# A change to a kernel

A Trainium2 kernel in raw Bass. Each change is traced through the code before it is run; then its result is given, and at the end why.

## The inputs

From the reference program:

~~~python
kernel_name = 'mk_flamingo_gated_d1_seqx_r2_28b499'
~~~

The reference program's inputs, by name, type and shape:

~~~text
x: float32 [8, 512, 512]
ctx_768: float32 [8, 77, 384]
mask_BxS2_bf1: bool [8, 77]
g_xattn: float32 [1]
g_ffn: float32 [1]
L0_xattn_g_norm: float32 [512]
L0_xattn_null_kv: float32 [2, 64]
L0_xattn_Wq: float32 [512, 1024]
L0_xattn_Wkv: float32 [384, 2048]
L0_xattn_Wout: float32 [1024, 512]
L0_xattn_g_out: float32 [512]
L0_ffn_W: float32 [8, 512, 512]
L0_ffn_b: float32 [8, 512]
L0_ffn_logits: float32 [8]
L0_ffn_u: float32 [8]
~~~

## The kernel

This version passes the check below. Parts that the changes do not touch are left out, as marked.

~~~python
from contextlib import ExitStack
import concourse.bass as bass
from concourse import mybir
F32 = mybir.dt.float32
F32R = mybir.dt.float32r
U32 = mybir.dt.uint32
U8 = mybir.dt.uint8
ALU = mybir.AluOpType
ACT = mybir.ActivationFunctionType
AX = mybir.AxisListType
P = 128
EPS = 1e-5
MASKED = 3.0e38
DH = 64
def flamingo_program(nc, x, ctx_t, mask, g_xattn, g_ffn, g_norm, null_kv, w_q, w_kv, w_out, g_out,
                     ffn_w, ffn_b, ffn_logits, ffn_u, out):
    B, N, D = x.shape
    C, BJ = ctx_t.shape
    J = BJ // B
    JN = J + 1
    INNER = w_q.shape[1]
    E = ffn_w.shape[0]
    TT = N // P
    DC = D // P
    CC = C // P
    NU = INNER // P
    HALF = NU // 2
    W2 = 2 * JN
    JH = BJ // 2
    VT = (BJ + P - 1) // P
# ... lines 31 to 34 left out
    def sb(name, shape, dt=F32):
        return stack.enter_context(nc.sbuf_tensor(name, shape, dt))
    def sem(name):
        return stack.enter_context(nc.semaphore(name))
    k_dram = nc.dram_tensor("k_dram", (2, INNER, BJ), F32, kind="Internal").ap()
    v_dram = nc.dram_tensor("v_dram", (BJ, INNER), F32, kind="Internal").ap()
    with stack:
        ps = stack.enter_context(nc.psum_tensor("ps", [P, 8, 512], F32))
        SCORE, WORK = 4, 5
        wq_hi = sb("wq_hi", [P, DC, INNER], F32R)
        wq_lo = sb("wq_lo", [P, DC, INNER], F32R)
        xt_hi = sb("xt_hi", [P, 2, DC, N], F32R)
        xt_lo = sb("xt_lo", [P, 2, DC, N], F32R)
        k_bd = sb("k_bd", [P, 2, NU, W2], F32R)
        v_sb = sb("v_sb", [JN, INNER])
        xin = sb("xin", [P, TT, D])
        stage = sb("stage", [P, 3, 1024])
# ... lines 52 to 60 left out
        route = sb("route", [1, 10, 8])
        route_i = sb("route_i", [1, 8], U32)
        x_stat = sb("x_stat", [P, TT, 6])
        x_mv = sb("x_mv", [P, TT, 2])
        x_var = sb("x_var", [P, TT])
        x_rstd = sb("x_rstd", [P, TT])
        y_stat = sb("y_stat", [P, TT, 6])
        y_mv = sb("y_mv", [P, TT, 2])
        y_var = sb("y_var", [P, TT])
        y_rstd = sb("y_rstd", [P, TT])
        z_stat = sb("z_stat", [P, TT, 6])
        z_mv = sb("z_mv", [P, TT, 2])
        z_var = sb("z_var", [P, TT])
        z_rstd = sb("z_rstd", [P, TT])
        z_nmr = sb("z_nmr", [P, TT])
        s_top = sb("s_top", [P, 2 * TT])
        s_sum = sb("s_sum", [P, 2 * TT])
        s_rcp = sb("s_rcp", [P, 2 * TT])
        early = ExitStack()
        with early:
            def esb(name, shape, dt=F32):
                return early.enter_context(nc.sbuf_tensor(name, shape, dt))
            wkv_hi = esb("wkv_hi", [P, 2, CC, INNER], F32R)
            wkv_lo = esb("wkv_lo", [P, 2, CC, INNER], F32R)
            ctx_in = esb("ctx_in", [P, CC, BJ])
            k_st = esb("k_st", [P, 3, 2, BJ], F32R)
            v_st = esb("v_st", [P, 2, INNER])
            ctx_hi = esb("ctx_hi", [P, CC, BJ], F32R)
            ctx_lo = esb("ctx_lo", [P, CC, BJ], F32R)
        wo_hi = sb("wo_hi", [P, NU, D], F32R)
        wo_lo = sb("wo_lo", [P, NU, D], F32R)
        wf_hi = sb("wf_hi", [P, DC, D], F32R)
        wf_lo = sb("wf_lo", [P, DC, D], F32R)
        q_hi = sb("q_hi", [P, N], F32R)
        q_lo = sb("q_lo", [P, N], F32R)
        prob = sb("prob", [P, 2, 2 * TT, JN])
        p_t = sb("p_t", [JN, 2, N])
        o_hi = sb("o_hi", [P, N], F32R)
        o_lo = sb("o_lo", [P, N], F32R)
        zn = sb("zn", [P, 2, D])
        row = sb("row", [P, TT, D])
        zt_hi = sb("zt_hi", [P, 2, DC, P], F32R)
        zt_lo = sb("zt_lo", [P, 2, DC, P], F32R)
        x_res = sb("x_res", [P, TT, D])
        mask_u8 = sb("mask_u8", [P, B * J], U8)
        s_ctx_in = [sem(f"s_ctx_in{c}") for c in range(CC)]
        s_gn_in = sem("s_gn_in")
        s_const_in = sem("s_const_in")
# ... lines 109 to 132 left out
        s_k_hi = sem("s_k_hi")
        s_k_lo = sem("s_k_lo")
        s_v_mm = sem("s_v_mm")
        s_v_act = sem("s_v_act")
        s_v_dve = sem("s_v_dve")
        s_kz = sem("s_kz")
        s_null_hi = sem("s_null_hi")
# ... lines 140 to 163 left out
        s_o_lo = sem("s_o_lo")
        s_xt_lo = sem("s_xt_lo")
        s_x_bn = sem("s_x_bn")
        s_x_mv = sem("s_x_mv")
# ... lines 168 to 174 left out
        s_z_mv = sem("s_z_mv")
        s_z_var = sem("s_z_var")
        s_z_nmr = sem("s_z_nmr")
        s_zt_lo = sem("s_zt_lo")
        s_res = sem("s_res")
        s_sub = sem("s_sub")
        s_prob = sem("s_prob")
        s_x_rstd = sem("s_x_rstd")
        s_xn = sem("s_xn")
        s_y_rstd = sem("s_y_rstd")
        s_z_rstd = sem("s_z_rstd")
        s_x1b = sem("s_x1b")
        chunks = [w_kv[c * P:(c + 1) * P, h * INNER:(h + 1) * INNER] for h in range(2) for c in range(CC)]
        chunks += [w_q[c * P:(c + 1) * P, :] for c in range(DC)]
        chunks += [w_out[2 * c * P:2 * (c + 1) * P, :].rearrange("(a p) d -> p a d", p=P) for c in range(NU // 2)]
        W_K, W_V, W_Q, W_O = 0, CC, 2 * CC, 2 * CC + DC
        W_F = W_O + NU // 2
        W_END = W_F + DC // 2
        def stage_of(n):
            s = stage[:, n % 3, :]
            return s if n < W_O else s.rearrange("p (a d) -> p a d", a=2)
        def parts_of(n):
            if n < W_Q:
                return wkv_hi[:, n // CC, n % CC, :], wkv_lo[:, n // CC, n % CC, :], None
            if n < W_O:
                c = n - W_Q
                return wq_hi[:, c, :], wq_lo[:, c, :], gn[:, c:c + 1]
            if n < W_F:
                c = 2 * (n - W_O)
                return wo_hi[:, c:c + 2, :], wo_lo[:, c:c + 2, :], None
            c = 2 * (n - W_F)
            return wf_hi[:, c:c + 2, :], wf_lo[:, c:c + 2, :], tanh_g[:, 1:2]
        EARLY_V = 2
        KEY_SPLITS = {7: CC + 2, 9: W_Q, 12: W_Q + 1}
        RING_SPLITS = {0: W_Q + 2, 3: W_Q + 3}
        def value_rows(n):
            return n // 2, min(P, BJ - n // 2 * P)
        def when(engine, semaphore, count):
            if not isinstance(count, int) or count > 0:
                engine.wait_ge(semaphore, count)
        def splits_in(b, u):
            if isinstance(b, int) and b == 0:
                return {1: [W_O], 3: [W_O + 1], 4: [W_O + 2], 5: [W_O + 3], 6: [W_F], 7: [W_F + 1]}.get(u, [])
            return []
        def run(engine, slot):
            for u in range(NU):
                slot(0, u)
            with engine.Fori(1, B - 1) as b:
                for u in range(NU):
                    slot(b, u)
            for u in range(NU):
                slot(B - 1, u)
            for u in range(3):
                slot(B, u)
        def has(b):
            if isinstance(b, int):
                return b < B, b + 1 < B, 0 < b < B
            return True, True, True
        def unit_back(b, u, lag):
            there = not isinstance(b, int) or 0 <= NU * b + u - lag < NU * B
            return there, (u - lag) % NU
        X_STATS_A, X_STATS_B = {0: [0], 1: [2]}, {0: [1], 1: [3]}
        X_NORM_A, X_NORM_B = {1: [0], 2: [2, 3]}, {1: [1]}
        X_TURN_5, X_TURN_7 = {1: [0], 3: [3]}, {1: [1], 2: [2]}
        ring = [("v", n) for n in range(4)] + [("x", 0), ("v", 4), ("x", 1), ("v", 5), ("x", 2), ("x", 3)]
        V_LATE = {0: (6, 7), 1: (8, 9)}
        assert 2 * VT == 10
        psum_scores = ps[:, SCORE, 0:2 * W2].rearrange("p (g j) -> p g j", j=JN)
        block = stack.enter_context(nc.Block())
        @block.sync
        def _(sp):
            def load_stage(n, src):
                if n >= 3:
                    sp.wait_ge(s_w_lo, n - 2)
                sp.dma_start(stage_of(n), src).then_inc(s_stage_in[n % 3], 16)
            def load_keys(b, h):
                for part in range(2):
                    for e in range(2):
                        src = k_dram[part, h * HALF * P:(h + 1) * HALF * P, bass.ds(b * J, J)]
                        src = src.rearrange("(u e d) j -> e d u j", u=HALF, e=2)[e]
                        dst = k_bd[DH * e:DH * (e + 1), part, h * HALF:(h + 1) * HALF, JN * e:JN * e + J]
                        sp.dma_start(dst.bitcast(F32), src).then_inc(s_k_in[h], 16)
            def load_values(b, h):
                cols = slice(h * HALF * P, (h + 1) * HALF * P)
                sp.dma_start(v_sb[0:J, cols], v_dram[bass.ds(b * J, J), cols]).then_inc(s_v_in[h], 16)
            def load_x(b, t):
                sp.dma_start(xin[:, t, :], x_tok[bass.ds(b * N + t * P, P), :]).then_inc(s_x_in[t], 16)
            for c in range(CC):
                sp.dma_start(ctx_in[:, c, :], ctx_t[c * P:(c + 1) * P, :]).then_inc(s_ctx_in[c], 16)
                load_stage(c, chunks[c])
            sp.dma_start(gn[:], g_norm).then_inc(s_gn_in, 16)
            for n in range(CC, W_Q):
                load_stage(n, chunks[n])
            for t in range(TT):
                load_x(0, t)
            for c in range(NU):
                sp.wait_ge(s_k_lo, 2 * (c + 1))
                for part in range(2):
                    sp.dma_start(k_dram[part, c * P:(c + 1) * P, :], k_st[:, c % 3, part, :].bitcast(F32))\
                        .then_inc(s_k_out[c % 3], 16)
                if c in (0, 1, 2, 5):
                    n = W_Q + min(c, 3)
                    load_stage(n, chunks[n])
            def store_values(m):
                rows = min(P, BJ - m * P)
                sp.wait_ge(s_v_act, m + 1)
                sp.wait_ge(s_v_dve, m + 1)
                sp.dma_start(v_dram[m * P:m * P + rows, :], v_st[0:rows, m % 2, :]).then_inc(s_v_out[m % 2], 16)
            store_values(0)
            store_values(1)
            sp.wait_ge(s_kz, 2)
            for i in range(3):
                sp.wait_ge(s_k_out[i], 32 * ((NU + 2 - i) // 3))
            load_keys(0, 0)
            sp.wait_ge(s_v_out[0], 16)
            for h in range(2):
                load_values(0, h)
            store_values(2)
            for t in range(TT):
                sp.wait_ge(s_xt_mm, t + 1)
                load_x(1, t)
            load_stage(W_O, chunks[W_O])
            load_keys(0, 1)
            store_values(3)
            load_stage(W_O + 1, chunks[W_O + 1])
            store_values(4)
            sp.wait_ge(s_expert, 1)
            expert = sp.value_load(route_i[0:1, 0:1], min_val=0, max_val=E - 1)
            sp.dma_start(bias[:], ffn_b[bass.ds(expert, 1), :].partition_broadcast(P)
                         .rearrange("p a d -> p (a d)")).then_inc(s_bias_in, 16)
            load_stage(W_O + 2, chunks[W_O + 2])
            load_stage(W_O + 3, chunks[W_O + 3])
            for c in range(DC // 2):
                src = ffn_w[bass.ds(expert, 1), 2 * c * P:2 * (c + 1) * P, :]
                load_stage(W_F + c, src.rearrange("a (c p) d -> p (a c) d", p=P))
            sp.wait_ge(s_v_out[0], 16 * ((VT + 1) // 2))
            sp.wait_ge(s_v_out[1], 16 * (VT // 2))
            def batch(b):
                cur, nxt, _ = has(b)
                prev = not (isinstance(b, int) and b == 0)
                if cur and prev:
                    when(sp, s_pv_mm, NU * b)
                    load_values(b, 1)
                if nxt:
# ... lines 319 to 342 left out
            batch(B - 1)
            batch(B)
            sp.wait_ge(s_out, 16 * TT * B)
        @block.tensor
        def _(pe):
            def three(out_ap, terms, first, last):
                mm = None
                for n, (a_hi, a_lo, b_hi, b_lo) in enumerate(terms):
                    pe.matmul(out_ap, a_hi, b_hi, start=(first and n == 0), stop=False)
                    pe.matmul(out_ap, a_lo, b_hi, start=False, stop=False)
                    mm = pe.matmul(out_ap, a_hi, b_lo, start=False, stop=(last and n == len(terms) - 1))
                return mm
            def turn_x(b, t, bank):
                pe.wait_ge(s_ident, 2)
                when(pe, s_xn, TT * b + t + 1)
                for c in range(DC):
                    mm = pe.transpose(ps[:, bank, c * P:(c + 1) * P], xin[:, t, c * P:(c + 1) * P], ident[:])
                mm.then_inc(s_xt_mm, 1)
            def keys(j, chunks_of_k):
                c, h = j // 2, j % 2
                cols, toks = slice(c * P, (c + 1) * P), slice(h * JH, (h + 1) * JH)
                return three(ps[:, (j + 2) % 8, 0:JH],
                             [(wkv_hi[:, 0, k, cols], wkv_lo[:, 0, k, cols], ctx_hi[:, k, toks], ctx_lo[:, k, toks])
                              for k in chunks_of_k], chunks_of_k[0] == 0, chunks_of_k[-1] == CC - 1)
            def values(n, bank):
                m, rows = value_rows(n)
                toks, cols = slice(m * P, m * P + rows), slice(n % 2 * 512, (n % 2 + 1) * 512)
                three(ps[0:rows, bank, :],
                      [(ctx_hi[:, k, toks], ctx_lo[:, k, toks], wkv_hi[:, 1, k, cols], wkv_lo[:, 1, k, cols])
                       for k in range(CC)], True, True).then_inc(s_v_mm, 1)
            for k in range(CC):
                pe.wait_ge(s_ctx_lo, k + 1)
                pe.wait_ge(s_w_lo, k + 1)
                for j in range(8):
                    mm = keys(j, [k])
                    if k == CC - 1:
                        mm.then_inc(s_k_mm, 1)
            for j in range(8, 2 * NU):
                pe.wait_ge(s_k_lo, j - 7)
                keys(j, list(range(CC))).then_inc(s_k_mm, 1)
            pe.wait_ge(s_w_lo, 2 * CC)
            for i, (kind, n) in enumerate(ring):
                if i < 8:
                    pe.wait_ge(s_k_lo, 9 + i)
                else:
                    before, n_before = ring[i - 8]
                    if before == "x":
                        pe.wait_ge(s_xt_lo, n_before + 1)
                    else:
                        pe.wait_ge((s_v_act, s_v_dve)[n_before % 2], n_before // 2 + 1)
                if kind == "x":
                    turn_x(0, n, (i + 2) % 8)
                    continue
                values(n, (i + 2) % 8)
            pe.wait_ge(s_v_act, 3)
            pe.wait_ge(s_v_dve, 3)
            pe.wait_ge(s_w_lo, W_O)
            def scores(b, u, half):
                for tt in range(2):
                    toks = slice((2 * half + tt) * P, (2 * half + tt + 1) * P)
                    mm = three(ps[:, SCORE, tt * W2:(tt + 1) * W2],
                               [(q_hi[:, toks], q_lo[:, toks], k_bd[:, 0, u, :], k_bd[:, 1, u, :])], True, True)
                mm.then_inc(s_s_mm, 1)
            def turn_z(b, t, bank):
                when(pe, s_zn, TT * (b - 1) + t + 1)
                for c in range(DC):
                    mm = pe.transpose(ps[:, bank, c * P:(c + 1) * P], zn[:, t % 2, c * P:(c + 1) * P], ident[:])
                mm.then_inc(s_zt_mm, 1)
            def feed_forward(b, t, bank):
                when(pe, s_zt_lo, TT * (b - 1) + t + 1)
                i = t % 2
                three(ps[:, bank, :], [(zt_hi[:, i, c, :], zt_lo[:, i, c, :], wf_hi[:, c, :], wf_lo[:, c, :])
                                       for c in range(DC)], True, True).then_inc(s_f_mm, 1)
            def slot(b, u):
                cur, nxt, prev = has(b)
                g = b * NU + u
                pv, vu = unit_back(b, u, 2)
                yv, yu = unit_back(b, u, 3)
                if cur:
                    if nxt and u in (2, 4):
                        when(pe, s_xt_lo, TT * (b + 1) + {2: 1, 4: 4}[u])
                    if prev and u in (6, 7):
                        when(pe, s_zt_lo, TT * (b - 1) + u - 4)
                    if u == 0:
                        when(pe, s_xt_lo, TT * (b + 1))
                    par = b % 2
                    cols = slice(u * P, (u + 1) * P)
                    three(ps[:, WORK, :], [(wq_hi[:, c, cols], wq_lo[:, c, cols], xt_hi[:, par, c, :], xt_lo[:, par, c, :])
                                           for c in range(DC)], True, True).then_inc(s_q_mm, 1)
                late = V_LATE.get(u, ()) if isinstance(b, int) and b == 0 else ()
                if late:
                    values(late[0], late[0] - 6)
                if pv:
                    when(pe, s_masked, 2 * g if cur else 2 * NU * B)
                    if not cur:
                        when(pe, s_o_lo, g - 2)
                    when(pe, s_prob, g - 1)
                    for e in range(2):
                        for t in range(TT):
                            mm = pe.transpose(ps[0:JN, WORK + 1 + e, t * P:(t + 1) * P],
                                              prob[:, u % 2, 2 * t + e, :], ident[:])
                        mm.then_inc(s_pt_mm, 1)
                if yv:
                    when(pe, s_o_lo, g - 2)
                    if yu % 2 == 0 and not (isinstance(b, int) and b > 1):
                        pe.wait_ge(s_w_lo, W_O + yu // 2 + 1)
                    for t in range(TT):
                        if yu == 0 and not (isinstance(b, int) and b == 0):
                            when(pe, s_y, TT * (b - 1) + t + 1)
                        toks = slice(t * P, (t + 1) * P)
                        three(ps[:, t, :], [(o_hi[:, toks], o_lo[:, toks], wo_hi[:, yu, :], wo_lo[:, yu, :])],
                              yu == 0, yu == NU - 1).then_inc(s_y_mm, 1)
                if cur:
                    if u % HALF == 0:
                        when(pe, s_k_in[u // HALF], 64 * (b + 1))
                        if isinstance(b, int) and b == 0:
                            pe.wait_ge(s_null, 1)
                    if u < 2 and not pv:
                        when(pe, s_masked, 2 * g)
                    when(pe, s_q_lo, g + 1)
                    for t in X_TURN_5.get(u, []) if nxt else []:
                        turn_x(b + 1, t, WORK)
                    if prev and u >= 5:
                        turn_z(b, u - 4, WORK)
                    scores(b, u, 0)
                if pv:
                    when(pe, s_pt, 2 * (g - 1))
                    if vu % HALF == 0:
                        vb = b if u >= 2 else b - 1
                        when(pe, s_v_in[vu // HALF], 16 * (vb + 1))
                        if isinstance(b, int) and b == 0:
                            pe.wait_ge(s_null_v, 16)
                    for e in range(2):
                        cols = slice(vu * P + e * DH, vu * P + (e + 1) * DH)
                        mm = pe.matmul(ps[DH * e:DH * (e + 1), WORK + 1, :], v_sb[:, cols], p_t[:, e, :],
                                       start=True, stop=True)
                    mm.then_inc(s_pv_mm, 1)
                if late:
                    values(late[1], late[1] - 6)
                for t in X_TURN_7.get(u, []) if nxt else []:
                    turn_x(b + 1, t, WORK + 2)
                if prev and u == 4:
                    turn_z(b, 0, WORK + 2)
                if prev and u >= 5:
                    if u == 5 and not (isinstance(b, int) and b > 1):
                        pe.wait_ge(s_w_lo, W_END)
                    feed_forward(b, u - 5, WORK + 2)
                    if u == 7:
                        when(pe, s_o_lo, g - 1)
                        feed_forward(b, 3, WORK + 1)
                if cur:
                    when(pe, s_masked, 2 * g + 1)
                    scores(b, u, 1)
            run(pe, slot)
            turn_z(B, 0, SCORE)
            for t in range(TT):
                if 0 < t < TT - 1:
                    turn_z(B, t + 1, SCORE + t + 1)
                pe.wait_ge(s_y, TT * (B - 1) + t + 1)
                feed_forward(B, t, t)
                if t == 0:
                    turn_z(B, 1, SCORE + 1)
        @block.scalar
        def _(act):
            def split_hi(n):
                hi, _, factor = parts_of(n)
                act.wait_ge(s_stage_in[n % 3], 16 * (n // 3 + 1))
                if n == W_Q:
                    act.wait_ge(s_gn_in, 16)
                if factor is None:
                    act.activation(hi, stage_of(n), ACT.Copy).then_inc(s_w_hi, 1)
                else:
                    act.activation(hi, stage_of(n), ACT.Copy, scale=factor).then_inc(s_w_hi, 1)
            def x_hi(b, t, bank):
                when(act, s_xt_mm, TT * b + t + 1)
                act.activation(xt_hi[:, b % 2, :, t * P:(t + 1) * P],
                               ps[:, bank, :].rearrange("p (c n) -> p c n", c=DC), ACT.Copy).then_inc(s_xt_hi, 1)
            act.dma_start(route[:, 0, :], ffn_logits.rearrange("(a e) -> a e", a=1)).then_inc(s_route_in, 16)
            act.dma_start(route[:, 1, :], ffn_u.rearrange("(a e) -> a e", a=1)).then_inc(s_route_in, 16)
            for c in range(CC):
                act.wait_ge(s_ctx_in[c], 16)
                act.activation(ctx_hi[:, c, :], ctx_in[:, c, :], ACT.Copy).then_inc(s_ctx_hi, 1)
                split_hi(c)
            def values_left(n, bank):
                m, rows = value_rows(n)
                if m >= 2:
                    act.wait_ge(s_v_out[m % 2], 16 * (m // 2))
                act.wait_ge(s_v_mm, n + 1)
                act.activation(v_st[0:rows, m % 2, 0:512], ps[0:rows, bank, :], ACT.Copy).then_inc(s_v_act, 1)
            act.wait_ge(s_route_in, 32)
            act.activation(route[:, 2, :], route[:, 1, :], ACT.Ln).then_inc(s_ra, 1)
# ... lines 534 to 541 left out
            act.activation(tanh_g[:], gates[:], ACT.Tanh).then_inc(s_tanh, 1)
            for n in range(CC, CC + EARLY_V):
                split_hi(n)
            for j in range(2 * NU):
# ... lines 546 to 549 left out
                act.activation(k_st[:, c % 3, 0, h * JH:(h + 1) * JH], ps[:, (j + 2) % 8, 0:JH], ACT.Copy,
                               scale=DH ** -0.5).then_inc(s_k_hi, 1)
                if j in KEY_SPLITS:
                    split_hi(KEY_SPLITS[j])
            for i, (kind, n) in enumerate(ring):
                if kind == "x":
                    x_hi(0, n, (i + 2) % 8)
                elif n % 2 == 0:
                    values_left(n, (i + 2) % 8)
                if i in RING_SPLITS:
                    split_hi(RING_SPLITS[i])
            act.wait_ge(s_kz, 2)
            act.wait_ge(s_null_in, 32)
# ... lines 563 to 566 left out
            def y_out(b, t):
                when(act, s_y_mm, TT * (b * NU - 1) + t + 1)
                act.activation(row[:, t, :], ps[:, t, :], ACT.Copy).then_inc(s_y, 1)
            def norm_z(b, t):
                when(act, s_z_nmr, TT * (b - 1) + t + 1)
                act.activation(zn[:, t % 2, :], row[:, t, :], ACT.Identity, bias=z_nmr[:, t:t + 1],
                               scale=z_rstd[:, t:t + 1]).then_inc(s_zn, 1)
            def z_hi(b, t, bank):
                when(act, s_zt_mm, TT * (b - 1) + t + 1)
                if t >= 2:
                    when(act, s_f_mm, TT * (b - 1) + t - 1)
                act.activation(zt_hi[:, t % 2, :, :], ps[:, bank, :].rearrange("p (c n) -> p c n", c=DC),
                               ACT.Copy).then_inc(s_zt_hi, 1)
            def slot(b, u):
                cur, nxt, prev = has(b)
                g = b * NU + u
                sv, _ = unit_back(b, u, 1)
                pv, _ = unit_back(b, u, 2)
                if prev and u >= 5:
                    norm_z(b, u - 4)
                if cur:
                    when(act, s_s_mm, 2 * g)
                    when(act, s_q_mm, g + 1)
                    act.activation(q_hi[:], ps[:, WORK, :], ACT.Copy).then_inc(s_q_hi, 1)
                if sv:
                    when(act, s_sub, g)
                    i = (u - 1) % 2
                    act.activation(prob[:, i, :, :], prob[:, i, :, :], ACT.Exp).then_inc(s_exp, 1)
                if isinstance(b, int) and b == 0 and u in V_LATE:
                    values_left(V_LATE[u][0], V_LATE[u][0] - 6)
                if pv:
                    when(act, s_pv_mm, g - 2)
                    for e in range(2):
                        when(act, s_pt_mm, 2 * (g - 2) + e + 1)
                        act.activation(p_t[:, e, :], ps[0:JN, WORK + 1 + e, :], ACT.Copy).then_inc(s_pt, 1)
                if prev and u == 4:
                    norm_z(b, 0)
                if prev and u == 2:
                    when(act, s_res_in, 16 * b)
                    for t in range(3):
                        y_out(b, t)
                for t in X_TURN_5.get(u, []) if nxt else []:
                    x_hi(b + 1, t, WORK)
                if prev and u >= 5:
                    z_hi(b, u - 4, WORK)
                if pv:
                    when(act, s_y_mm, TT * (g - 2))
                    when(act, s_pv_mm, g - 1)
                    act.activation(o_hi[:], ps[:, WORK + 1, :], ACT.Copy).then_inc(s_o_hi, 1)
                for t in X_TURN_7.get(u, []) if nxt else []:
                    x_hi(b + 1, t, WORK + 2)
                if prev and u == 4:
                    z_hi(b, 0, WORK + 2)
                if prev and u == 2:
                    y_out(b, 3)
                for n in splits_in(b, u):
                    if n == W_O:
                        act.wait_ge(s_v_mm, 2 * VT)
                    split_hi(n)
            run(act, slot)
            when(act, s_res_in, 16 * B)
            for t in range(TT):
                y_out(B, t)
            for t in range(TT):
                norm_z(B, t)
                z_hi(B, t, SCORE + t)
        @block.vector
        def _(dve):
            def split_lo(n):
                hi, lo, factor = parts_of(n)
                dve.wait_ge(s_w_hi, n + 1)
                if factor is None:
                    dve.tensor_tensor(lo, stage_of(n), hi.bitcast(F32), ALU.subtract).then_inc(s_w_lo, 1)
                else:
                    dve.scalar_tensor_tensor(out=lo, in0=stage_of(n), scalar=factor, in1=hi.bitcast(F32),
                                             op0=ALU.mult, op1=ALU.subtract).then_inc(s_w_lo, 1)
            def after(semaphore, count):
                if not isinstance(count, int):
                    count = dve.snap(dve.to_reg(count))
                    dve.wait_ge(s_ctx_lo, 1)
                dve.wait_ge(semaphore, count)
            def x_stats(b, t):
                dve.wait_ge(s_x_in[t], 16 * (b + 1))
                dve.bn_stats(x_stat[:, t, :], xin[:, t, :]).then_inc(s_x_bn, 1)
                after(s_x_bn, TT * b + t + 1)
                dve.bn_aggr(x_mv[:, t, :], x_stat[:, t, :]).then_inc(s_x_mv, 1)
                dve.wait_ge(s_x_mv, TT * b + t + 1)
                dve.tensor_scalar(x_var[:, t:t + 1], x_mv[:, t, 1:2], 1.0 + EPS, EPS * EPS,
                                  ALU.mult, ALU.add).then_inc(s_x_var, 1)
            def x_norm(b, t):
                when(dve, s_x_rstd, TT * b + t + 1)
                dve.tensor_scalar(xin[:, t, :], xin[:, t, :], x_mv[:, t, 0:1], x_rstd[:, t:t + 1],
                                  ALU.subtract, ALU.mult).then_inc(s_xn, 1)
            def x_lo(b, t, bank):
                when(dve, s_xt_hi, TT * b + t + 1)
                cols = slice(t * P, (t + 1) * P)
                dve.tensor_tensor(xt_lo[:, b % 2, :, cols], ps[:, bank, :].rearrange("p (c n) -> p c n", c=DC),
                                  xt_hi[:, b % 2, :, cols].bitcast(F32), ALU.subtract).then_inc(s_xt_lo, 1)
            def values_right(n, bank):
                m, rows = value_rows(n)
                if m >= 2:
                    dve.wait_ge(s_v_out[m % 2], 16 * (m // 2))
                dve.wait_ge(s_v_mm, n + 1)
                dve.tensor_copy(v_st[0:rows, m % 2, 512:1024], ps[0:rows, bank, :]).then_inc(s_v_dve, 1)
            dve.memset(k_bd[:, 0].bitcast(F32), 0.0).then_inc(s_kz, 1)
            dve.memset(k_bd[:, 1].bitcast(F32), 0.0).then_inc(s_kz, 1)
            for c in range(CC):
                dve.wait_ge(s_ctx_hi, c + 1)
                dve.tensor_tensor(ctx_lo[:, c, :], ctx_in[:, c, :], ctx_hi[:, c, :].bitcast(F32),
                                  ALU.subtract).then_inc(s_ctx_lo, 1)
                split_lo(c)
                if c == CC - 1:
                    dve.wait_ge(s_route_in, 32)
                    dve.tensor_reduce(route[:, 8, 0:1], route[:, 0, :], AX.X, ALU.max, negate=True).then_inc(s_rd, 1)
# ... lines 681 to 683 left out
            dve.tensor_scalar(route[:, 5, :], route[:, 0, :], route[:, 8, 0:1], route[:, 9, 1:2],
                              ALU.add, ALU.subtract).then_inc(s_rd, 1)
            dve.wait_ge(s_mask_in, 16)
            dve.tensor_scalar(mask_bias[:, :, 0:J], mask_u8[:].rearrange("p (b j) -> p b j", b=B), 1.0, MASKED,
                              ALU.subtract, ALU.mult).then_inc(s_mask, 1)
            dve.wait_ge(s_rd, 3)
            dve.tensor_tensor(route[:, 6, :], route[:, 5, :], route[:, 3, :], ALU.subtract).then_inc(s_rd, 1)
            dve.wait_ge(s_rd, 4)
            dve.max(route[:, 7, :], route[:, 6, :]).then_inc(s_rd, 1)
            dve.wait_ge(s_rd, 5)
            dve.max_index(route_i[:], route[:, 7, :], route[:, 6, :]).then_inc(s_expert, 1)
            for n in range(CC, CC + EARLY_V):
                split_lo(n)
            for j in range(2 * NU):
                c, h = j // 2, j % 2
                dve.wait_ge(s_k_hi, j + 1)
                toks = slice(h * JH, (h + 1) * JH)
                dve.scalar_tensor_tensor(out=k_st[:, c % 3, 1, toks], in0=ps[:, (j + 2) % 8, 0:JH], scalar=DH ** -0.5,
                                         in1=k_st[:, c % 3, 0, toks].bitcast(F32), op0=ALU.mult,
                                         op1=ALU.subtract).then_inc(s_k_lo, 1)
                if j in KEY_SPLITS:
                    split_lo(KEY_SPLITS[j])
                if j in (8, 10, 12, 14):
                    x_stats(0, j // 2 - 4)
                if j in (10, 12, 14):
                    x_norm(0, j // 2 - 5)
            for i, (kind, n) in enumerate(ring):
                if i == 0:
                    x_norm(0, TT - 1)
                if kind == "x":
                    x_lo(0, n, (i + 2) % 8)
                elif n % 2 == 1:
                    values_right(n, (i + 2) % 8)
                if i in RING_SPLITS:
                    split_lo(RING_SPLITS[i])
            dve.wait_ge(s_null_hi, 2)
            for e in range(2):
                rows = slice(DH * e, DH * (e + 1))
                nl = dve.scalar_tensor_tensor(out=k_bd[rows, 1, :, JN * e + J], in0=null_k[rows, 0:1].to_broadcast([DH, NU]),
                                              scalar=DH ** -0.5, in1=k_bd[rows, 0, :, JN * e + J].bitcast(F32),
                                              op0=ALU.mult, op1=ALU.subtract)
            nl.then_inc(s_null, 1)
            dve.wait_ge(s_gout_in, 16)
            dve.wait_ge(s_tanh, 1)
            dve.tensor_scalar(gout[:], gout[:], tanh_g[:, 0:1], None, ALU.mult)
            def y_stats(b, tiles):
                for t in tiles:
                    when(dve, s_y, TT * (b - 1) + t + 1)
                    dve.bn_stats(y_stat[:, t, :], row[:, t, :]).then_inc(s_y_bn, 1)
            def y_moments(b, tiles):
                after(s_y_bn, TT * (b - 1) + tiles[-1] + 1)
                for t in tiles:
                    dve.bn_aggr(y_mv[:, t, :], y_stat[:, t, :]).then_inc(s_y_mv, 1)
                dve.wait_ge(s_y_mv, TT * (b - 1) + tiles[-1] + 1)
                span = slice(tiles[0], tiles[-1] + 1)
                dve.tensor_scalar(y_var[:, span], y_mv[:, span, 1], EPS, None, ALU.add).then_inc(s_y_var, 1)
            def y_gain(b, t):
                dve.scalar_tensor_tensor(out=row[:, t, :], in0=row[:, t, :], scalar=y_mv[:, t, 0:1], in1=gout[:],
                                         op0=ALU.subtract, op1=ALU.mult).then_inc(s_yg, 1)
            def x1(b, t, powers):
                when(dve, s_y_rstd, powers)
                dve.wait_ge(s_yg, TT * (b - 1) + t + 1)
                dve.scalar_tensor_tensor(out=row[:, t, :], in0=row[:, t, :], scalar=y_rstd[:, t:t + 1],
                                         in1=x_res[:, t, :], op0=ALU.mult, op1=ALU.add).then_inc(s_x1, 1)
            def x1_stats(b, t):
                dve.wait_ge(s_x1, TT * (b - 1) + t + 1)
                dve.bn_stats(z_stat[:, t, :], row[:, t, :]).then_inc(s_z_bn, 1)
                after(s_z_bn, TT * (b - 1) + t + 1)
                dve.bn_aggr(z_mv[:, t, :], z_stat[:, t, :]).then_inc(s_z_mv, 1)
                dve.wait_ge(s_z_mv, TT * (b - 1) + t + 1)
                dve.tensor_scalar(z_var[:, t:t + 1], z_mv[:, t, 1:2], EPS, None, ALU.add).then_inc(s_z_var, 1)
            def z_shift(b, t):
                when(dve, s_z_rstd, TT * (b - 1) + t + 1)
                dve.scalar_tensor_tensor(out=z_nmr[:, t:t + 1], in0=z_mv[:, t, 0:1], scalar=-1.0,
                                         in1=z_rstd[:, t:t + 1], op0=ALU.mult, op1=ALU.mult).then_inc(s_z_nmr, 1)
            def z_lo(b, t, bank):
                when(dve, s_zt_hi, TT * (b - 1) + t + 1)
                dve.tensor_tensor(zt_lo[:, t % 2, :, :], ps[:, bank, :].rearrange("p (c n) -> p c n", c=DC),
                                  zt_hi[:, t % 2, :, :].bitcast(F32), ALU.subtract).then_inc(s_zt_lo, 1)
            def result(b, t, bank):
                when(dve, s_x1b, TT * (b - 1) + t + 1)
                when(dve, s_f_mm, TT * (b - 1) + t + 1)
                dve.tensor_tensor(row[:, t, :], ps[:, bank, :], row[:, t, :], ALU.add).then_inc(s_res, 1)
            def unmask(b, u, half):
                when(dve, s_s_mm, 2 * (b * NU + u) + half + 1)
                dve.tensor_tensor(prob[:, u % 2, 4 * half:4 * half + 4, :], psum_scores,
                                  mask_bias[:, bass.ds(b, 1), :].to_broadcast([P, 4, JN]),
                                  ALU.add).then_inc(s_masked, 1)
            def slot(b, u):
# ... lines 773 to 784 left out
                if prev and u in (4, 5, 6):
                    y_gain(b, u - 3)
                    x1(b, u - 3, b)
                for t in X_NORM_A.get(u, []) if nxt else []:
                    x_norm(b + 1, t)
                for t in X_STATS_A.get(u, []) if nxt and not first else []:
                    x_stats(b + 1, t)
                if cur:
                    when(dve, s_q_hi, g + 1)
# ... lines 794 to 799 left out
                    when(dve, s_prob, g - 1)
                    dve.reciprocal(s_rcp[:], s_sum[:]).then_inc(s_rcp_ok, 1)
                if prev and u == 4:
                    z_shift(b, 0)
                if prev and u in (4, 5, 6):
                    x1_stats(b, u - 3)
                if prev and u == 3:
                    y_gain(b, 0)
                    x1(b, 0, b)
                for t in (X_STATS_A.get(u, []) if first else []) + X_STATS_B.get(u, []) if nxt else []:
                    x_stats(b + 1, t)
                for t in X_NORM_B.get(u, []) if nxt else []:
                    x_norm(b + 1, t)
                if isinstance(b, int) and b == 0 and u == 5:
                    dve.wait_ge(s_bias_in, 16)
                    dve.tensor_scalar(bias[:], bias[:], tanh_g[:, 1:2], None, ALU.mult).then_inc(s_bias, 1)
                if cur:
                    if u == 0 and isinstance(b, int) and b == 0:
                        dve.wait_ge(s_mask, 1)
                    when(dve, s_pt_mm, 2 * (g - 1))
                    unmask(b, u, 0)
                if isinstance(b, int) and b == 0 and u in V_LATE:
                    values_right(V_LATE[u][1], V_LATE[u][1] - 6)
                for t in X_TURN_5.get(u, []) if nxt else []:
                    x_lo(b + 1, t, WORK)
                if prev and u >= 5:
                    z_lo(b, u - 4, WORK)
                if prev and u == 2:
                    y_stats(b, [0, 1])
                if pv:
                    when(dve, s_o_hi, g - 1)
                    dve.tensor_tensor(o_lo[:], ps[:, WORK + 1, :], o_hi[:].bitcast(F32), ALU.subtract)\
                        .then_inc(s_o_lo, 1)
                for t in X_TURN_7.get(u, []) if nxt else []:
                    x_lo(b + 1, t, WORK + 2)
                if prev and u == 4:
                    z_lo(b, 0, WORK + 2)
                if prev and u >= 5:
                    result(b, u - 5, WORK + 2)
                if prev and u == 7:
                    result(b, 3, WORK + 1)
                if cur:
                    unmask(b, u, 1)
                    when(dve, s_masked, 2 * g + 2)
                    dve.tensor_reduce(s_top[:], prob[:, u % 2, :, :], AX.X, ALU.max).then_inc(s_top_ok, 1)
# ... lines 845 to 847 left out
            def lag(t):
                y_stats(B, [t])
                y_moments(B, [t])
# ... lines 851 to 871 left out
        def _(pool):
            def spread(ap):
                return ap.rearrange("p (g o) -> p g o", o=1).to_broadcast([P, 2 * TT, JN])
            def x_power(b, t):
                when(pool, s_x_var, TT * b + t + 1)
                pool.tensor_tensor(x_rstd[:, t:t + 1], x_var[:, t:t + 1], half_neg[:, 0:1], ALU.pow)\
                    .then_inc(s_x_rstd, 1)
            def z_power(b, t):
                when(pool, s_z_var, TT * (b - 1) + t + 1)
                pool.tensor_tensor(z_rstd[:, t:t + 1], z_var[:, t:t + 1], half_neg[:, 0:1], ALU.pow)\
                    .then_inc(s_z_rstd, 1)
            def add_bias(b, t):
                when(pool, s_zn, TT * (b - 1) + t + 1)
                pool.tensor_tensor(row[:, t, :], row[:, t, :], bias[:], ALU.add).then_inc(s_x1b, 1)
# ... lines 886 to 890 left out
            pool.dma_start(v_sb[J:JN, :].rearrange("a (h d) -> a h d", d=DH),
                          null_kv[1:2, :].rearrange("a (h d) -> a h d", h=1).to_broadcast([1, INNER // DH, DH]))\
                .then_inc(s_null_v, 16)
            pool.dma_start(mask_u8[:], mask.rearrange("b j -> (b j)").partition_broadcast(P)).then_inc(s_mask_in, 16)
# ... lines 895 to 902 left out
            def slot(b, u):
# ... lines 904 to 916 left out
                if sv:
                    when(pool, s_rcp_ok, g)
                    pool.tensor_tensor(prob[:, i, :, :], prob[:, i, :, :], spread(s_rcp[:]), ALU.mult)\
                        .then_inc(s_prob, 1)
                for t in {0: [0, 1], 1: [2, 3]}.get(u, []) if nxt else []:
                    x_power(b + 1, t)
                if prev and u >= 4:
# ... lines 924 to 929 left out
            def y_power(t):
                pool.wait_ge(s_y_var, B + t)
                pool.tensor_tensor(y_rstd[:, t:t + 1], y_var[:, t:t + 1], half_neg[:, 0:1], ALU.pow)\
                    .then_inc(s_y_rstd, 1)
# ... lines 934 to 942 left out
_INS = ["x", "ctx_768", "mask_BxS2_bf1", "g_xattn", "g_ffn", "L0_xattn_g_norm", "L0_xattn_null_kv", "L0_xattn_Wq",
        "L0_xattn_Wkv", "L0_xattn_Wout", "L0_xattn_g_out", "L0_ffn_W", "L0_ffn_b", "L0_ffn_logits", "L0_ffn_u"]
def kernel(**inputs):
# ... lines 946 to 951 left out
    for name in _INS:
# ... lines 953 to 961 left out
        args.append(nc.dram_tensor(f"in_{name}", a.shape, mb.dt.from_np(a.dtype), kind="ExternalInput").ap())
    shape = inputs["x"].shape
    args.append(nc.dram_tensor("out_0", shape, mb.dt.float32, kind="ExternalOutput").ap())
    flamingo_program(nc, *args)
    r = run_bass_kernel_spmd(nc, [arrays], core_ids=[0])
    return r.results[0]["out_0"]
~~~

## The check

Each version is built for the chip and then run in the instruction-level simulator with its race detector on. The run must end, and the outputs must be finite and agree with the reference within bounds. A version can fail by a data race, a semaphore race, a deadlock, NaN or inf, wrong values, a read of memory that it has not written, or a refusal by the build. The simulator fills memory that was never written with NaN and refuses most reads of bytes that still belong to an earlier tile.

## Change 1, to the kernel above

~~~diff
--- before.py
+++ after.py
@@ -80,8 +80,10 @@
         with early:
             def esb(name, shape, dt=F32):
                 return early.enter_context(nc.sbuf_tensor(name, shape, dt))
-            wkv_hi = esb("wkv_hi", [P, 2, CC, INNER], F32R)
-            wkv_lo = esb("wkv_lo", [P, 2, CC, INNER], F32R)
+            wk_hi = esb("wk_hi", [P, CC, INNER], F32R)
+            wk_lo = esb("wk_lo", [P, CC, INNER], F32R)
+            wv_hi = esb("wv_hi", [P, CC, INNER], F32R)
+            wv_lo = esb("wv_lo", [P, CC, INNER], F32R)
             ctx_in = esb("ctx_in", [P, CC, BJ])
             k_st = esb("k_st", [P, 3, 2, BJ], F32R)
             v_st = esb("v_st", [P, 2, INNER])
@@ -194,8 +196,10 @@
             s = stage[:, n % 3, :]
             return s if n < W_O else s.rearrange("p (a d) -> p a d", a=2)
         def parts_of(n):
+            if n < W_V:
+                return wk_hi[:, n, :], wk_lo[:, n, :], None
             if n < W_Q:
-                return wkv_hi[:, n // CC, n % CC, :], wkv_lo[:, n // CC, n % CC, :], None
+                return wv_hi[:, n - W_V, :], wv_lo[:, n - W_V, :], None
             if n < W_O:
                 c = n - W_Q
                 return wq_hi[:, c, :], wq_lo[:, c, :], gn[:, c:c + 1]
@@ -205,8 +209,8 @@
             c = 2 * (n - W_F)
             return wf_hi[:, c:c + 2, :], wf_lo[:, c:c + 2, :], tanh_g[:, 1:2]
         EARLY_V = 2
-        KEY_SPLITS = {7: CC + 2, 9: W_Q, 12: W_Q + 1}
-        RING_SPLITS = {0: W_Q + 2, 3: W_Q + 3}
+        KEY_SPLITS = {7: CC + 2, 9: W_Q, 11: W_Q + 1, 13: W_Q + 2}
+        RING_SPLITS = {0: W_Q + 3}
         def value_rows(n):
             return n // 2, min(P, BJ - n // 2 * P)
         def when(engine, semaphore, count):
@@ -214,7 +218,7 @@
                 engine.wait_ge(semaphore, count)
         def splits_in(b, u):
             if isinstance(b, int) and b == 0:
-                return {1: [W_O], 3: [W_O + 1], 4: [W_O + 2], 5: [W_O + 3], 6: [W_F], 7: [W_F + 1]}.get(u, [])
+                return {1: [W_O], 2: [W_O + 1], 4: [W_O + 2], 5: [W_O + 3], 6: [W_F], 7: [W_F + 1]}.get(u, [])
             return []
         def run(engine, slot):
             for u in range(NU):
@@ -236,8 +240,8 @@
         X_STATS_A, X_STATS_B = {0: [0], 1: [2]}, {0: [1], 1: [3]}
         X_NORM_A, X_NORM_B = {1: [0], 2: [2, 3]}, {1: [1]}
         X_TURN_5, X_TURN_7 = {1: [0], 3: [3]}, {1: [1], 2: [2]}
-        ring = [("v", n) for n in range(4)] + [("x", 0), ("v", 4), ("x", 1), ("v", 5), ("x", 2), ("x", 3)]
-        V_LATE = {0: (6, 7), 1: (8, 9)}
+        ring = [("v", n) for n in range(4)] + [("x", t) for t in range(TT)]
+        V_LATE = {0: (4, 5), 1: (6, 7), 2: (8, 9)}
         assert 2 * VT == 10
         psum_scores = ps[:, SCORE, 0:2 * W2].rearrange("p (g j) -> p g j", j=JN)
         block = stack.enter_context(nc.Block())
@@ -289,10 +293,10 @@
             sp.wait_ge(s_v_out[0], 16)
             for h in range(2):
                 load_values(0, h)
-            store_values(2)
             for t in range(TT):
                 sp.wait_ge(s_xt_mm, t + 1)
                 load_x(1, t)
+            store_values(2)
             load_stage(W_O, chunks[W_O])
             load_keys(0, 1)
             store_values(3)
@@ -362,13 +366,13 @@
                 c, h = j // 2, j % 2
                 cols, toks = slice(c * P, (c + 1) * P), slice(h * JH, (h + 1) * JH)
                 return three(ps[:, (j + 2) % 8, 0:JH],
-                             [(wkv_hi[:, 0, k, cols], wkv_lo[:, 0, k, cols], ctx_hi[:, k, toks], ctx_lo[:, k, toks])
+                             [(wk_hi[:, k, cols], wk_lo[:, k, cols], ctx_hi[:, k, toks], ctx_lo[:, k, toks])
                               for k in chunks_of_k], chunks_of_k[0] == 0, chunks_of_k[-1] == CC - 1)
             def values(n, bank):
                 m, rows = value_rows(n)
                 toks, cols = slice(m * P, m * P + rows), slice(n % 2 * 512, (n % 2 + 1) * 512)
                 three(ps[0:rows, bank, :],
-                      [(ctx_hi[:, k, toks], ctx_lo[:, k, toks], wkv_hi[:, 1, k, cols], wkv_lo[:, 1, k, cols])
+                      [(ctx_hi[:, k, toks], ctx_lo[:, k, toks], wv_hi[:, k, cols], wv_lo[:, k, cols])
                        for k in range(CC)], True, True).then_inc(s_v_mm, 1)
             for k in range(CC):
                 pe.wait_ge(s_ctx_lo, k + 1)
@@ -382,20 +386,13 @@
                 keys(j, list(range(CC))).then_inc(s_k_mm, 1)
             pe.wait_ge(s_w_lo, 2 * CC)
             for i, (kind, n) in enumerate(ring):
-                if i < 8:
-                    pe.wait_ge(s_k_lo, 9 + i)
-                else:
-                    before, n_before = ring[i - 8]
-                    if before == "x":
-                        pe.wait_ge(s_xt_lo, n_before + 1)
-                    else:
-                        pe.wait_ge((s_v_act, s_v_dve)[n_before % 2], n_before // 2 + 1)
+                pe.wait_ge(s_k_lo, 9 + i)
                 if kind == "x":
                     turn_x(0, n, (i + 2) % 8)
                     continue
                 values(n, (i + 2) % 8)
-            pe.wait_ge(s_v_act, 3)
-            pe.wait_ge(s_v_dve, 3)
+            pe.wait_ge(s_v_act, 2)
+            pe.wait_ge(s_v_dve, 2)
             pe.wait_ge(s_w_lo, W_O)
             def scores(b, u, half):
                 for tt in range(2):
@@ -431,7 +428,10 @@
                                            for c in range(DC)], True, True).then_inc(s_q_mm, 1)
                 late = V_LATE.get(u, ()) if isinstance(b, int) and b == 0 else ()
                 if late:
-                    values(late[0], late[0] - 6)
+                    if u == 2:
+                        pe.wait_ge(s_v_act, 3)
+                        pe.wait_ge(s_v_dve, 3)
+                    values(late[0], (late[0] - 4) % 4)
                 if pv:
                     when(pe, s_masked, 2 * g if cur else 2 * NU * B)
                     if not cur:
@@ -478,7 +478,7 @@
                                        start=True, stop=True)
                     mm.then_inc(s_pv_mm, 1)
                 if late:
-                    values(late[1], late[1] - 6)
+                    values(late[1], (late[1] - 4) % 4)
                 for t in X_TURN_7.get(u, []) if nxt else []:
                     turn_x(b + 1, t, WORK + 2)
                 if prev and u == 4:
@@ -593,7 +593,7 @@
                     i = (u - 1) % 2
                     act.activation(prob[:, i, :, :], prob[:, i, :, :], ACT.Exp).then_inc(s_exp, 1)
                 if isinstance(b, int) and b == 0 and u in V_LATE:
-                    values_left(V_LATE[u][0], V_LATE[u][0] - 6)
+                    values_left(V_LATE[u][0], (V_LATE[u][0] - 4) % 4)
                 if pv:
                     when(act, s_pv_mm, g - 2)
                     for e in range(2):
@@ -620,7 +620,7 @@
                 if prev and u == 2:
                     y_out(b, 3)
                 for n in splits_in(b, u):
-                    if n == W_O:
+                    if n == W_O + 2:
                         act.wait_ge(s_v_mm, 2 * VT)
                     split_hi(n)
             run(act, slot)
@@ -703,13 +703,11 @@
                                          op1=ALU.subtract).then_inc(s_k_lo, 1)
                 if j in KEY_SPLITS:
                     split_lo(KEY_SPLITS[j])
-                if j in (8, 10, 12, 14):
-                    x_stats(0, j // 2 - 4)
-                if j in (10, 12, 14):
-                    x_norm(0, j // 2 - 5)
+                for t in {5: [0, 1], 7: [2], 8: [3]}.get(j, []):
+                    x_stats(0, t)
+                for t in {8: [0, 1], 10: [2, 3]}.get(j, []):
+                    x_norm(0, t)
             for i, (kind, n) in enumerate(ring):
-                if i == 0:
-                    x_norm(0, TT - 1)
                 if kind == "x":
                     x_lo(0, n, (i + 2) % 8)
                 elif n % 2 == 1:
@@ -819,7 +817,7 @@
                     when(dve, s_pt_mm, 2 * (g - 1))
                     unmask(b, u, 0)
                 if isinstance(b, int) and b == 0 and u in V_LATE:
-                    values_right(V_LATE[u][1], V_LATE[u][1] - 6)
+                    values_right(V_LATE[u][1], (V_LATE[u][1] - 4) % 4)
                 for t in X_TURN_5.get(u, []) if nxt else []:
                     x_lo(b + 1, t, WORK)
                 if prev and u >= 5:
~~~

### Trace

1. Hunks in order.
- `wkv_hi/lo` become `wk_hi, wk_lo, wv_hi, wv_lo`, in the early region later reused by `wo_*`, `wf_*`, `q_*` and others.
- `parts_of` follows the new names.
- `KEY_SPLITS` and `RING_SPLITS` move weight splits, and `splits_in` moves `W_O + 1` to u=2.
- `ring` shrinks to 8 entries, and `V_LATE` covers values 4..9.
- SP moves `store_values(2)` behind `load_x(1,t)`.
- `keys` and `values` read the new names.
- The ring waits are simplified, and the trailing waits drop to 2.
- A u==2 wait of 3 is added, and the late banks become `(n-4)%4`, on PE, ACT and DVE.
- The ACT wait on `s_v_mm` moves from `W_O` to `W_O + 2`.
- `x_stats` and `x_norm` of batch 0 move earlier.

2. Shapes. `stage` [P,3,1024] with `values` over two 512-column halves gives INNER=1024 and NU=8. The 512-column x tile gives D=512, DC=4, and TT=4. The split list 0..CC-1, CC, CC+1, CC+2, W_Q must be gapless, because `split_lo` waits `s_w_hi >= n+1`. So W_Q=CC+3 and CC=3. Then W_V=3, W_Q=6, W_O=10, W_F=14 and W_END=16.

3. Early layout per partition. Each k or v half is 3*1024*4=12288 B. That gives `wk_hi` 0..12288, `wk_lo` ..24576, `wv_hi` ..36864, `wv_lo` ..49152. The sum equals the old two tensors, so `ctx_in` and everything behind it keep their offsets. The late tensors start at the same base: `wo_hi` 0..16384, `wo_lo` 16384..32768, `wf_hi` ..40960, `wf_lo` ..49152, then `q_hi` over `ctx_in`.

4. Does an early `wo` split overwrite live value weights? Chunk W_O writes `wo_hi` 0..4096 and `wo_lo` 16384..20480. Chunk W_O+1 writes 4096..8192 and 20480..24576. All of these lie in `wk_*`, whose last readers are the keys. By then ACT has evacuated all 16 key groups. Chunk W_O+2 puts `wo_lo` at 24576..28672, exactly the start of `wv_hi`. Its `if n == W_O + 2: act.wait_ge(s_v_mm, 2 * VT)` holds ACT, and DVE follows through `dve.wait_ge(s_w_hi, n + 1)`. W_O+3 and both W_F chunks come later on both engines. The moved wait sits on the right chunk.

5. Late values run until slot 2 now. Which overlay tensors are written in slots 0..2? `q_*`, `prob`, `p_t` and `o_*` occupy 49152 up to 61440+64*JN. `v_st` starts at 49152+36*BJ. 2*VT==10 makes BJ at least 514, giving at least 67656. For example, J=77 and B=8 give 66432 against 71328. `ctx_hi` and `ctx_lo` lie beyond `v_st`. `row`, `zn` and `zt_*` are first written in batch 1. The x_res load is in a left-out part of `batch`, but SP runs `batch` after both full `s_v_out` waits, so values are done by then.

6. Split order is now 5 at j=7, 6 at j=9, 7 at j=11, 8 at j=13 and 9 at ring 0. It is still gapless. SP at c=2 stores `k_st` first, then `load_stage(8)` waits `s_w_lo>=6`, which split 5 meets at j=7. ACT at j=6 needs only the c=0 store. SP at c=5 waits `s_k_lo>=12`, and `load_stage(9)` waits `s_w_lo>=7`, met at j=9. Split 7 uses the load issued at c=1, split 8 the one at c=2, and split 9 the one at c=5. No cycle results.

7. Batch-0 x. The loads are issued before SP's c loop, so `x_stats` at j=5,7,8 needs nothing later. At j=8 `x_norm` 0 and 1 needs `s_x_rstd>=2`, and at j=10 it needs 4. `x_var` reaches 4 at j=8. The Pool preamble is partly left out, so its place for `x_power(0,t)` is not visible. The printed wait asks only for `s_x_var`. Each `x_stats` comes before the in-place `x_norm` of its tile.

8. Ring banks: v0..v3 in 2,3,4,5 and x0..x3 in 6,7,0,1. Key j=8+i used bank (i+2)%8, and `pe.wait_ge(s_k_lo, 9 + i)` releases it for every i=0..7. The old else branch has no i left to serve. `s_v_act>=2` covers values 0 and 2, and `s_v_dve>=2` covers 1 and 3. Thus banks 2..5 are free, WORK=5 and SCORE=4 included.

9. Late banks. Slot 0 writes values 4 and 5 into banks 0 and 1. x2 and x3 left them by `s_xt_lo>=4`, waited at u==0, and DVE had waited `s_xt_hi`. Slot 1 writes 6 and 7 into banks 2 and 3, freed in step 8. Slot 2 writes 8 and 9 into banks 0 and 1 again. The added waits of 3 mean exactly that `values_left(4)` and `values_right(5)` are complete.

10. Does y accumulation in banks 0..3 at slot 3 meet an unread value? PE waits `s_o_lo>=1` there. In DVE slot 2, `values_right(9)` precedes the `o_lo` of unit 0. In ACT slot 2, `values_left(8)` precedes `o_hi`, which `o_lo` waits for. The Trainium skill's PSUM page calls the ScalarE and VectorE queues strict FIFO. Values 6 and 7 were evacuated a slot earlier. The distance is shorter than before, but both reads are still on the chain.

11. Slot 2 deadlock check.
- PE needs `s_v_act` and `s_v_dve` at 3, both from slot 0.
- ACT `values_left(8)` needs `s_v_mm>=9`, issued ahead of the `prob` transposes, so ACT reaches the `p_t` copies.
- PE then runs scores half 0, PV and values(9). DVE's unmask half 0 comes before `values_right(9)`.
- `turn_x(1,2)` needs `s_xn>=7`, and DVE's `X_NORM_A[2]` comes earlier in that slot.

12. `v_st` reuse. Values 4 and 5 wait `s_v_out[0]>=16`, values 6 and 7 wait `s_v_out[1]>=16`, and values 8 and 9 wait `s_v_out[0]>=32`, which is store 2. SP store 2 waits counts of 3 from slot 0. DVE slot 0 runs `x_stats(1,0)` before `values_right(5)` and needs `load_x(1,0)`. If store 2 stood in front of that load, there would be a cycle. The moved line puts the loads first, waiting only `s_xt_mm`.

13. W_O+1. SP loads stage 11 after store 3, which needs values 6 and 7 of slot 1, and `s_w_lo>=9`. ACT splits it at the end of slot 2. PE wants `s_w_lo>=12` at u=5. DVE's call of `split_lo` for these is left out. W_O+2 is loaded after store 4 (slot 2) and split in slot 4, before PE's demand of 13 at u=7.

14. Weighing. No fault is found. The riskiest new access is the early `wo_lo` write beside live `wv_hi`. It is closed by the exact 24576-byte boundary and the wait at `W_O + 2`. Next comes bank 0/1 reuse, closed by the u==2 waits and `s_o_lo`. The forecast is that the version passes, with some doubt left for unseen Pool and SP lines.

Verdict before the run: it passes the check (chance of passing: 90 in 100).

### Result

The version passed the check.

## Why change 1 passed

A near version deadlocked:

~~~text
DeadlockException: Deadlock detected!
simulate(): machine quiescent with 58 timeline(s) still parked — deadlock:
  core 0 I-120: parked on SemWait { wait: SyncWait { sync_type: semaphore, id: 143, ant_name: Some("s_v_dve"), wait_mode: sem_ge_imm, wait_value: Some(3), wait_reg: None }, receive_overhead_ns: 0 }
  core 0 I-2499: parked on SemWait { wait: SyncWait { sync_type: semaphore, id: 150, ant_name: Some("s_s_mm"), wait_mode: sem_ge_imm, wait_value: Some(2), wait_reg: None }, receive_overhead_ns: 4 }
[cut]
~~~

From that version to this one:

~~~diff
--- before.py
+++ after.py
@@ -210,6 +210,6 @@
             return wf_hi[:, c:c + 2, :], wf_lo[:, c:c + 2, :], tanh_g[:, 1:2]
         EARLY_V = 2
-        KEY_SPLITS = {7: CC + 2, 9: W_Q, 12: W_Q + 1}
-        RING_SPLITS = {0: W_Q + 2, 2: W_Q + 3}
+        KEY_SPLITS = {7: CC + 2, 9: W_Q, 11: W_Q + 1, 13: W_Q + 2}
+        RING_SPLITS = {0: W_Q + 3}
         def value_rows(n):
             return n // 2, min(P, BJ - n // 2 * P)
@@ -294,8 +294,8 @@
             for h in range(2):
                 load_values(0, h)
-            store_values(2)
             for t in range(TT):
                 sp.wait_ge(s_xt_mm, t + 1)
                 load_x(1, t)
+            store_values(2)
             load_stage(W_O, chunks[W_O])
             load_keys(0, 1)
@@ -704,11 +704,9 @@
                 if j in KEY_SPLITS:
                     split_lo(KEY_SPLITS[j])
-                if j in (8, 10, 12, 14):
-                    x_stats(0, j // 2 - 4)
-                if j in (10, 12, 14):
-                    x_norm(0, j // 2 - 5)
+                for t in {5: [0, 1], 7: [2], 8: [3]}.get(j, []):
+                    x_stats(0, t)
+                for t in {8: [0, 1], 10: [2, 3]}.get(j, []):
+                    x_norm(0, t)
             for i, (kind, n) in enumerate(ring):
-                if i == 0:
-                    x_norm(0, TT - 1)
                 if kind == "x":
                     x_lo(0, n, (i + 2) % 8)
~~~

The easiest place to break is a cycle through batch 1's x load. `V_LATE` moves value 5 into slot 0, so `values_right(5)` runs after `x_stats(1, 0)` on the in-order VectorE queue. That one waits `s_x_in[0]` at 32, which only `load_x(1, 0)` supplies. SP's `store_values(2)` waits `s_v_dve` at 3, which only `values_right(5)` supplies. With the store ahead of the loads, each waits for the other.

The near version has exactly that order. Its message shows a wait for `s_v_dve` at 3. The engine is not named, but SP's store is likely: PE, also short of `scores(0, 0, 1)`, could not have reached its slot 2. The `s_s_mm` wait at 2 is likely ACT opening slot 1, behind `scores(0, 0, 1)`, which needs VectorE's first `unmask`.

Here the loop over `load_x(1, t)` comes first and needs only `s_xt_mm`, raised in the ring before any slot. The original kernel also stored first. It was protected because values 4 and 5 were in `ring`, evacuated before slot 0. The rule comes from the code's wait order plus the PSUM page's strict FIFO for the VectorE queue.

The trace in hindsight. The forecast was right. Step 12 decided it: it named the cycle that the near version's message shows and closed it with the moved line. Step 14 ranked the `wo_lo` overlay as riskiest. Its boundary recounts to 24576 bytes and its wait to 10 values. Step 5's overlay comparison at J=77 and B=8 uses the shapes in the input list. Step 6's account of ACT at j=6, step 7's Pool preamble and step 13's VectorE splits rest on left-out lines. The pass settles the deadlock doubts for these shapes in the simulator; a chip run was not run.

To carry over. When work moves from a preamble into a later slot, list what its engine waits on earlier in that slot. Then check that no queue which must supply those waits first blocks on the moved work.
